# A change to a kernel

A Trainium2 kernel in raw Bass for eight cores. Each change is traced through the code before it is run; then its result is given, and at the end why.

## The inputs

From the reference program:

~~~python
kernel_name = 'mk_prb_d1_jaxref_2048_b0e0e7'
def setup_inputs(seed: int = 0):
    np.random.seed(seed)
    _w = jnp.asarray
    def _L0_attn_setup():
        import jax, jax.numpy as jnp
        import numpy as np
        key = jax.random.key(seed)
        k1, k2, k3, k4 = jax.random.split(key, 4)
        B, S, E, A = (4, 4096, 2048, 2048)
        scale = 1.0 / np.sqrt(E)
        return {'embedded': jax.random.normal(k1, (B, S, E), dtype=jnp.float32), 'Wk': jax.random.normal(k2, (A, E), dtype=jnp.float32) * scale, 'Wq': jax.random.normal(k3, (A, E), dtype=jnp.float32) * scale, 'Wv': jax.random.normal(k4, (A, E), dtype=jnp.float32) * scale}
    _L0_attn_in = _L0_attn_setup()
    def _L0_ffn_setup():
        import jax, jax.numpy as jnp
        import numpy as np
        LHS_BITS = 8
        RHS_BITS = 8
        def fake_quant(x, bits, axes):
            qmax = 2.0 ** (bits - 1) - 1.0
            amax = jnp.max(jnp.abs(x), axis=axes, keepdims=True)
            scale = jnp.where(amax > 0, amax / qmax, jnp.ones_like(amax))
            q = jnp.clip(jnp.round(x / scale), -qmax, qmax) * scale
            return x + jax.lax.stop_gradient(q - x)
        key = jax.random.key(seed)
        k1, k2, k3 = jax.random.split(key, 3)
        B, S, D, F = (4, 2048, 2048, 2048)
        x = jax.random.normal(k1, (B, S, D), dtype=jnp.float32)
        kernel = jax.random.normal(k2, (D, F), dtype=jnp.float32) * (1.0 / np.sqrt(D))
        bias = jax.random.normal(k3, (F,), dtype=jnp.float32) * 0.02
        return {'x': x, 'kernel': kernel, 'bias': bias}
    _L0_ffn_in = _L0_ffn_setup()
    _d = {
        "L0_attn_embedded": _L0_attn_in["embedded"],
        "L0_attn_Wk": _L0_attn_in["Wk"],
        "L0_attn_Wq": _L0_attn_in["Wq"],
        "L0_attn_Wv": _L0_attn_in["Wv"],
        "L0_ffn_kernel": _L0_ffn_in["kernel"],
        "L0_ffn_bias": _L0_ffn_in["bias"],
    }
    _x0 = _d["L0_attn_embedded"]
    _d["L0_attn_embedded"] = jax.random.normal(jax.random.fold_in(jax.random.key(seed), 1), (4, 4096, 2048), dtype=_x0.dtype)
    del _x0
    return _d
~~~

## The kernel

This version passes the check below. Parts that the changes do not touch are left out, as marked.

~~~python
import math
import numpy as np
from contextlib import ExitStack
import concourse.bass as bass
import concourse.mybir as mybir
from concourse.bass_utils import run_bass_kernel_spmd
F32 = mybir.dt.float32
BF16 = mybir.dt.bfloat16
AF = mybir.ActivationFunctionType
ALU = mybir.AluOpType
AX = mybir.AxisListType
S = 4096
E = 2048
NCH = E // 128
NT = S // 256
NG = NT // 4
RSQ = 1.0 / math.sqrt(E)
MAGIC = 12582912.0
NEGBIG = -1.0e30
LOWEST = -3.0e38
KB = 256
CONST_W = 1232
POOL_W = CONST_W + 203 * KB
ORDER = [("D", 0), ("D", 1), ("F", 0), ("H", 0), ("F", 1), ("D", 2), ("H", 1), ("F", 2), ("D", 3), ("H", 2),
         ("F", 3), ("H", 3)]
P_PLACES = {("D", 1): (0, range(4, 10), (8,)), ("H", 0): (1, range(1, 15), (8,)),
            ("H", 1): (2, range(4, 15), (5, 11)), ("H", 2): (3, range(5, 15), (4, 9, 14))}
PIECES = [(0, 1), (1, 1), (2, 2), (4, 2), (6, 2), (8, 2), (10, 2), (12, 2), (14, 2)]
B_BANKS = (0, 1, 2, 3, 6, 7)
class Names:
    pass
class Mem:
    def __init__(self, pool_h, ps_h):
        self.f = pool_h.ap()
        self.b = pool_h.bitcast(BF16).ap()
        self.ps = ps_h.ap()
        self.psb = ps_h.bitcast(BF16).ap()
        self.off = 0
        self.base = {"X": CONST_W, "Q": CONST_W + 64 * KB, "R": CONST_W + 128 * KB}
    def const(self, n):
        o = self.off
        self.off = o + (n + 3) // 4 * 4
        assert self.off <= CONST_W
        return self.f[:, o:o + n]
    def f32(self, region, kb, n):
        o = self.base[region] + kb * KB
        return self.f[:, o:o + n]
    def bf16(self, region, kb, n):
        o = 2 * (self.base[region] + kb * KB)
        return self.b[:, o:o + n]
    def bank(self, b, n=512):
        return self.ps[:, 512 * b:512 * b + n]
    def bankb(self, b, n=1024):
        return self.psb[:, 1024 * b:1024 * b + n]
def buffers(m):
# ... lines 56 to 59 left out
    v.identb = m.b[:, 2 * o:2 * o + 128]
    v.srow = m.const(NT)
# ... lines 62 to 71 left out
    v.scales = [m.const(4), m.const(4)]
    v.rcb = [m.const(256), m.const(256)]
# ... lines 74 to 80 left out
    v.m = [m.bf16("X", 4 * e, E) for e in range(16)]
    v.x = [m.f32("R", 32 + 8 * k, E) for k in range(3)]
    v.xnb = [m.bf16("R", 56 + 4 * k, E) for k in range(2)]
    v.nxb = [m.bf16("R", 64 + 4 * k, E) for k in range(2)]
    v.xnT = [m.bf16("R", 16 * k, 4 * E) for k in range(2)]
    v.fk = [m.f32("R", 32 + 16 * k, 2 * E) for k in range(2)]
    v.scb = m.f32("R", 64, E)
    v.stage = [m.bf16("R", 72 + k, 512) for k in range(3)]
    v.nk = m.bf16("Q", 0, 16 * E)
    v.bqb = m.f32("R", 32, E)
    v.nxl = [m.bf16("R", 8 * k, 2 * E) for k in range(2)]
    v.y = [m.f32("R", 40 + 8 * k, E) for k in range(2)]
    v.nyb = [m.bf16("R", 56 + 4 * k, E) for k in range(2)]
    v.xo = [m.f32("X", 32 + 8 * k, E) for k in range(2)]
    v.xob = [m.bf16("X", 48 + 4 * k, E) for k in range(2)]
    v.xoT = m.bf16("X", 56, 2 * E)
# ... lines 97 to 105 left out
def semaphores(sem):
    s = Names()
    s.ident = sem("ident_loaded")
    s.identb = sem("identb_loaded")
# ... lines 110 to 114 left out
    s.xnT = [sem("xnT%d_loaded" % k) for k in range(2)]
    s.fk = [sem("fk%d_loaded" % k) for k in range(2)]
    s.bias = sem("bias_loaded")
    s.rows = sem("rows_bounced")
    s.nxl = [sem("nx%d_loaded" % k) for k in range(2)]
    s.xo = [sem("xother%d_loaded" % k) for k in range(2)]
    s.xoT = sem("xnT_other_loaded")
    s.masks = sem("masks_loaded")
    s.ring = [sem("ring%d_loaded" % k) for k in range(4)]
    s.ringw = [sem("ring%d_wv_loaded" % k) for k in range(4)]
    s.qp = [sem("qp%d_loaded" % k) for k in range(2)]
    s.xf = [sem("xin%d_loaded" % k) for k in range(4)]
    s.ny = [sem("nyin%d_loaded" % k) for k in range(2)]
    s.st = [sem("stage%d_stored" % k) for k in range(3)]
    s.xns = [sem("xn%d_stored" % k) for k in range(2)]
    s.nxs = [sem("nx%d_stored" % k) for k in range(2)]
    s.xto = sem("xnT_own_stored")
    s.xtx = sem("xnT_other_stored")
    s.nys = [sem("ny%d_stored" % k) for k in range(2)]
# ... lines 134 to 136 left out
    s.pB = sem("pe_q_jobs")
    s.pC = sem("pe_ffn_jobs")
    s.pD = sem("pe_score_jobs")
    s.pE = sem("pe_p_transposed")
    s.pF = sem("pe_pv_items")
    s.pH = sem("pe_out_jobs")
    s.pmx = sem("pe_max_transposed")
    s.aM = sem("act_m_evicted")
    s.aQ = sem("act_q_evicted")
    s.asd = sem("act_root")
    s.axn = sem("act_xn_cast")
    s.anx = sem("act_nx_cast")
    s.ank = sem("act_nk_cast")
    s.aon = sem("act_other_normalised")
    s.any = sem("act_ny_cast")
    s.aexp = sem("act_exp")
# ... lines 153 to 161 left out
    s.dsc = sem("dve_scales")
# ... lines 163 to 173 left out
def score_jobs(G):
    return [(b, j) for b in range(2 * G + 2) for j in range(4) if b <= 2 * G or j >= 2]
def score_jobs_before(G):
    return sum(len(score_jobs(g)) for g in range(G))
def p_groups(G):
    return [(j, b) for j in range(4) for b in range(2 * G + 1 + j // 2)]
def p_groups_before(G):
    return sum(len(p_groups(g)) for g in range(G))
def half_block(G, j, b):
    return j % 2 == 0 and b == 2 * G + j // 2
def home(G, b):
    return b + 2 if G == 1 else b
def exps(G, j):
    last = 2 * G + j // 2
    if j % 2:
        return [(0, last + 1, False)]
    return ([(0, last, False)] if last else []) + [(last, 1, True)]
def exps_until(G, j):
    n = sum(len(exps(g, i)) for g in range(G) for i in range(4))
    return n + sum(len(exps(G, i)) for i in range(j + 1))
def pv_items(G):
    nb = 2 * G + 2
    return [(es, b, min(4, nb - b)) for es in range(4) for b in range(0, nb, 4)]
def pv_items_before(G):
    return sum(len(pv_items(g)) for g in range(G))
def ring_items(s):
    items = []
    released = [None] * 4
    uses = {}
    def add(stage, G, part, done):
        r = len(items)
        z = (0, 1, 2, 0, 1, 3)[r] if r < 6 else (2, 0, 1, 3)[(r - 6) % 4]
        loaded = (s.ringw if stage == "H" else s.ring)[z]
        uses[(stage == "H", z)] = uses.get((stage == "H", z), 0) + 1
        items.append((stage, G, part, z, loaded, 32 * uses[(stage == "H", z)], released[z]))
        released[z] = done
    for stage, G in ORDER:
        if stage == "D":
            jobs = score_jobs(G)
            for b in range(2 * G + 2):
                done = 1 + max(i for i, job in enumerate(jobs) if job[0] == b)
                add("D", G, b, (s.pD, score_jobs_before(G) + done))
        elif stage == "F":
            for i, part in enumerate(pv_items(G)):
                add("F", G, part, (s.pF, pv_items_before(G) + i + 1))
        else:
            for a in range(4):
                add("H", G, a, (s.pH, 16 * G + 4 * a + 4))
    return items
def p_places(stage, G):
    if (stage, G) not in P_PLACES:
        return {}, None
    Ge, jobs, chunks = P_PLACES[(stage, G)]
    spots = [(i, c) for i in jobs for c in chunks]
    n = len(p_groups(Ge))
    assert len(spots) >= n
    return {spot: k for k, spot in enumerate(spots[:n])}, Ge
def pv_copied(s, G, c):
    return (s.dF, c + 1) if G == 0 else (s.aF, 16 * (G - 1) + c + 1)
def job_banks():
    jobs, slabs, nxt = {}, {}, 0
    for stage, G in ORDER:
        if stage == "F":
            first = 4 if last < 4 else 0
            for es in range(4):
                slabs[(G, es)] = (first + 4 * es) % 8
            nxt = 0 if slabs[(G, 3)] == 4 else 4
        else:
            for i in range(len(score_jobs(G)) if stage == "D" else 16):
                jobs[(stage, G, i)] = last = nxt
                nxt = (nxt + 1) % 6
    return jobs, slabs
def build_nc():
    nc = bass.Bass("TRN2", target_bir_lowering=False)
    d = Names()
    d.xo = nc.dram_tensor("xo", [NT, 128, E], F32, kind="ExternalInput").ap()
    d.xx = nc.dram_tensor("xx", [NT, 128, E], F32, kind="ExternalInput").ap()
    d.wq0 = nc.dram_tensor("wq0", [128, 16, 1024], F32, kind="ExternalInput").ap()
    d.wq1 = nc.dram_tensor("wq1", [8, 128, 16, 128], F32, kind="ExternalInput").ap()
    d.wk = nc.dram_tensor("wk", [4, 128, 16, 512], F32, kind="ExternalInput").ap()
    d.wv = nc.dram_tensor("wv", [4, 128, 16, 512], F32, kind="ExternalInput").ap()
    d.fker = nc.dram_tensor("fker", [8, 128, 16, 256], F32, kind="ExternalInput").ap()
    d.fbias = nc.dram_tensor("fbias", [1, E], F32, kind="ExternalInput").ap()
    d.masks = nc.dram_tensor("masks", [128, 768], F32, kind="ExternalInput").ap()
    d.ident = nc.dram_tensor("ident", [128, 128], F32, kind="ExternalInput").ap()
    d.out = nc.dram_tensor("out", [NT, 128, E], F32, kind="ExternalOutput").ap()
    d.xnS = nc.dram_tensor("xnS", [S, E], BF16, kind="Internal").ap()
    d.xnTo = nc.dram_tensor("xnTo", [8, 128, 16, 256], BF16, kind="Internal").ap()
    d.xnTx = nc.dram_tensor("xnTx", [8, 128, 16, 256], BF16, kind="Internal").ap()
    d.qpS = nc.dram_tensor("qpS", [4, 128, 16, 512], BF16, kind="Internal").ap()
    d.nxS = nc.dram_tensor("nxS", [NT * 128, E], BF16, kind="Internal").ap()
    d.nyS = nc.dram_tensor("nyS", [NT, 128, E], BF16, kind="Internal").ap()
    d.rowS = nc.dram_tensor("rowS", [2, 8, 2, 128], F32, kind="Internal").ap()
    with ExitStack() as es:
        pool_h = es.enter_context(nc.sbuf_tensor("pool", [128, POOL_W], F32))
        ps_h = es.enter_context(nc.psum_tensor("pspool", [128, 4096], F32))
        m = Mem(pool_h, ps_h)
        u = buffers(m)
        s = semaphores(lambda name: es.enter_context(nc.semaphore(name)))
# ... lines 273 to 276 left out
            def _(e):
                sync_program(e, d, u, s)
            @block.gpsimd
            def _(e):
                gpsimd_program(e, d, u, s)
            @block.tensor
            def _(e):
                tensor_program(e, m, u, s)
            @block.scalar
            def _(e):
                scalar_program(e, d, m, u, s)
            @block.vector
            def _(e):
                vector_program(e, m, u, s)
    return nc
def chunk3(ap, k):
    return ap.rearrange("p (c k) -> p c k", k=k)
def chunk3(ap, k):
    return ap.rearrange("p (c k) -> p c k", k=k)
def ring_load(q, d, u, item):
    stage, G, part, z, loaded, _, released = item
    dst = u.ring[z]
    if released:
        q.wait_ge(released[0], released[1])
    if stage == "D":
        d3 = chunk3(dst, 512)
        q.dma_start(out=d3[:, :, 0:256], in_=d.xnTo[part]).then_inc(loaded, 16)
        q.dma_start(out=d3[:, :, 256:512], in_=d.xnTx[part]).then_inc(loaded, 16)
    elif stage == "F":
        es, b, nb = part
        for h in range(2):
            rows = d.xnS[512 * b + 256 * nb * h:512 * b + 256 * nb * (h + 1), 512 * es:512 * es + 512]
            q.dma_start(out=chunk3(dst[:, 1024 * nb * h:1024 * nb * (h + 1)], 512),
                        in_=rows.rearrange("(k p) e -> p k e", p=128)).then_inc(loaded, 16)
    else:
        for h in range(2):
            q.dma_start(out=chunk3(dst[:, 4096 * h:4096 * h + 4096], 512),
                        in_=d.wv[part, :, 8 * h:8 * h + 8, :]).then_inc(loaded, 16)
def sync_program(q, d, u, s):
    q.dma_start(out=u.identf, in_=d.ident).then_inc(s.ident, 16)
    def load_xnT(G):
        for k in range(2):
            q.wait_ge(s.xns[k], 16 * (2 * G + 2))
        for b in (2 * G, 2 * G + 1):
            for c in range(NCH):
                q.dma_start(out=u.xnT[G % 2][:, 512 * c + 256 * (b % 2):512 * c + 256 * (b % 2) + 256],
                            in_=d.xnS[512 * b:512 * b + 256, 128 * c:128 * c + 128],
                            transpose=True).then_inc(s.xnT[G % 2], 16)
    def store_xnT(G):
        q.wait_ge(s.xnT[G % 2], 512 * (G // 2 + 1))
        for b in (2 * G, 2 * G + 1):
            q.dma_start(out=d.xnTo[b], in_=chunk3(u.xnT[G % 2], 512)[:, :, 256 * (b % 2):256 * (b % 2) + 256]
                        ).then_inc(s.xto, 16)
    def load_nx(k):
        for c in range(NCH):
            q.dma_start(out=u.nxl[k % 2][:, 256 * c:256 * c + 256],
                        in_=d.nxS[256 * k:256 * k + 256, 128 * c:128 * c + 128],
                        transpose=True).then_inc(s.nxl[k % 2], 16)
    def load_other(k):
        for z in range(2):
            q.wait_ge(s.xns[z], 16 * (NT // 2 + k + 1))
        if k:
            q.wait_ge(s.xtx, 16 * k)
        for c in range(NCH):
            q.dma_start(out=u.xoT[:, 256 * c:256 * c + 256],
                        in_=d.xnS[512 * k + 256:512 * k + 512, 128 * c:128 * c + 128],
                        transpose=True).then_inc(s.xoT, 16)
    def load_qp(G):
        q.dma_start(out=u.qo[G % 2], in_=d.qpS[G].rearrange("p c k -> p (c k)")).then_inc(s.qp[G % 2], 16)
    q.wait_ge(s.pA, 48)
    load_xnT(0)
    store_xnT(0)
    q.wait_ge(s.pA, 64)
    load_xnT(1)
    store_xnT(1)
    for G in (2, 3):
        q.wait_ge(s.pB, 16 * (G - 1))
        q.wait_ge(s.xto, 32 * (G - 1))
        load_xnT(G)
        store_xnT(G)
    items = ring_items(s)
    q.wait_ge(s.pB, 48)
    q.wait_ge(s.xto, 96)
    for k in range(2):
        q.wait_ge(s.nxs[k], 128)
    load_nx(0)
    load_nx(1)
    q.wait_ge(s.pB, 64)
    for k in range(3):
        q.wait_ge(s.st[k], 16 * ((63 - k) // 3 + 1))
    q.dma_start(out=u.masks, in_=d.masks).then_inc(s.masks, 16)
    q.wait_ge(s.xto, 128)
    load_qp(0)
    for k in range(NT // 2):
        if k + 2 < NT // 2:
            q.wait_ge(s.pC, 8 * (k + 1))
            load_nx(k + 2)
        load_other(k)
        if k == 5:
            q.wait_ge(s.xtx, 32)
            ring_load(q, d, u, items[0])
            ring_load(q, d, u, items[1])
    q.wait_ge(s.aon, NT)
    ring_load(q, d, u, items[2])
    q.wait_ge(s.pC, 64)
    load_qp(1)
    q.wait_ge(s.xtx, 128)
    for r in range(3, len(items)):
        stage, G, part = items[r][0:3]
        if stage == "D" and part == 0 and G >= 2:
            q.wait_ge(s.pH, 16 * (G - 1))
            load_qp(G)
        if stage != "H":
# ... lines 390 to 394 left out
def gpsimd_program(g, d, u, s):
    def load_wq(e):
        g.dma_start(out=chunk3(u.wq[e], 128), in_=d.wq1[e]).then_inc(s.wq[e], 16)
    def load_wk(q):
        g.dma_start(out=chunk3(u.wk[q % 2], 512), in_=d.wk[q]).then_inc(s.wk[q - 1], 16)
    def load_x(n):
        if n >= 3:
            g.wait_ge(s.anx, n - 2)
        g.dma_start(out=u.x[n % 3], in_=d.xo[n]).then_inc(s.x[n % 3], 16)
    for z, (c, n) in enumerate(PIECES):
        g.dma_start(out=chunk3(u.wk[0][:, 512 * c:512 * (c + n)], 512), in_=d.wk[0, :, c:c + n, :]
                    ).then_inc(s.wk0[z], 16)
        g.dma_start(out=chunk3(u.wq0[:, 1024 * c:1024 * (c + n)], 1024), in_=d.wq0[:, c:c + n, :]
                    ).then_inc(s.wq0[z], 16)
    load_wq(0)
    load_wq(1)
    load_x(0)
    for e in range(2, 8):
        load_wq(e)
    load_wk(1)
    load_x(1)
    load_x(2)
    g.dma_start(out=u.identb, in_=d.ident).then_inc(s.identb, 16)
    g.wait_ge(s.pA, 16)
    load_wk(2)
    for n in range(3, 7):
        load_x(n)
    g.wait_ge(s.pA, 32)
    load_wk(3)
    for n in range(7, NT):
        load_x(n)
    def load_fk(z):
        g.dma_start(out=chunk3(u.fk[z % 2], 256), in_=d.fker[z]).then_inc(s.fk[z % 2], 16)
    g.wait_ge(s.anx, NT)
    load_fk(0)
    for k in range(2):
        g.wait_ge(s.xns[k], 128)
        g.wait_ge(s.nxs[k], 128)
    load_fk(1)
    for z in range(8):
        g.wait_ge(s.dsc, z + 1)
        for t in range(2):
            g.dma_start(out=d.rowS[t, z].rearrange("h p -> p h"), in_=u.scales[z % 2][:, 2 * t:2 * t + 2],
                        allow_slow_non_contiguous=True).then_inc(s.rows, 16)
        g.wait_ge(s.rows, 64 * z + 32)
        for t, dst in ((0, u.scb[:, 256 * z:256 * z + 256]), (1, u.rcb[z % 2])):
            g.dma_start(out=dst, in_=d.rowS[t, z:z + 1].rearrange("o h p -> o (h p)").partition_broadcast(128)
                        ).then_inc(s.rows, 16)
        if 1 <= z and z + 1 < 8:
            g.wait_ge(s.ank, z)
            load_fk(z + 1)
    g.wait_ge(s.ank, 7)
    g.dma_start(out=u.bqb, in_=d.fbias.partition_broadcast(128)).then_inc(s.bias, 16)
    def load_other(n):
        g.dma_start(out=u.xo[n % 2], in_=d.xx[n]).then_inc(s.xo[n % 2], 16)
    g.wait_ge(s.pB, 64)
    load_other(0)
    load_other(1)
# ... lines 453 to 460 left out
    def rows(t, z):
        return t[4 * (z // 4):4 * (z // 4) + 4, :, 512 * (z % 4):512 * (z % 4) + 512].rearrange("j p k -> p j k")
    def load_xf(t):
        g.dma_start(out=chunk3(u.xf[t % 4], 512), in_=rows(d.xo, t)).then_inc(s.xf[t % 4], 16)
    def load_ny(t):
        g.dma_start(out=chunk3(u.ny[t % 2], 512), in_=rows(d.nyS, t)).then_inc(s.ny[t % 2], 16)
# ... lines 467 to 487 left out
    for k in range(4):
        g.wait_ge(s.out[k], 64 if k < 3 else 48)
def tensor_program(t, m, u, s):
    copied = [None] * 8
    def bank_free(b):
        if copied[b]:
            t.wait_ge(copied[b][0], copied[b][1])
    for z, (c0, n) in enumerate(PIECES):
        t.wait_ge(s.wk0[z], 16)
        t.wait_ge(s.wq0[z], 16)
        for c in range(c0, c0 + n):
# ... lines 499 to 502 left out
                    p.then_inc(s.pA, 1)
                    copied[e] = (s.aM, e + 1)
    for i in range(8, 64):
        q, e, b = i // 16, i % 16, i % 8
        bank_free(b)
        if q == 0:
            t.wait_ge(s.wq[e - 8], 16)
# ... lines 510 to 514 left out
            p = t.matmul(m.bank(b), lhs, u.wk[q % 2][:, 512 * c:512 * c + 512], start=c == 0, stop=c == NCH - 1)
        p.then_inc(s.pA, 1)
        copied[b] = (s.aM, i + 1)
    for i in range(64):
        G, e, b = i // 16, i % 16, B_BANKS[i % 6]
        bank_free(b)
        if e == 0:
            t.wait_ge(s.xnT[G % 2], 512 * (G // 2 + 1))
        for c in range(NCH):
            if i == 0 and c == NCH - 1:
                t.wait_ge(s.aM, 64)
            p = t.matmul(m.bank(b), u.m[c][:, 128 * e:128 * e + 128], u.xnT[G % 2][:, 512 * c:512 * c + 512],
                         start=c == 0, stop=c == NCH - 1)
        p.then_inc(s.pB, 1)
        copied[b] = (s.aQ, i + 1)
        if i % 6 == 0 and 6 <= i <= 48:
            z = i // 6 - 1
            if z == 0:
                t.wait_ge(s.ident, 16)
# ... lines 534 to 539 left out
            copied[4 + z % 2] = (s.drd, z + 1)
    t.wait_ge(s.ank, 8)
    for i in range(64):
        n, f, b = i // 4, i % 4, i % 8
        bank_free(b)
        if f == 0 and n % 2 == 0:
            t.wait_ge(s.nxl[n // 2 % 2], 256 * (n // 4 + 1))
        for c in range(NCH):
            p = t.matmul(m.bank(b), u.nxl[n // 2 % 2][:, 256 * c + 128 * (n % 2):256 * c + 128 * (n % 2) + 128],
                         u.nk[:, E * c + 512 * f:E * c + 512 * f + 512], start=c == 0, stop=c == NCH - 1)
        p.then_inc(s.pC, 1)
        copied[b] = (s.dC, i + 1)
    items = ring_items(s)
    job_bank, slab_bank = job_banks()
    r = 0
    def ring_loaded():
        t.wait_ge(items[r][4], items[r][5])
        return u.ring[items[r][3]]
    def transpose_p(G, i):
        j, b = p_groups(G)[i]
        k = p_groups_before(G) + i
        if b == 0:
            t.wait_ge(s.aexp, exps_until(G, j))
        bank_free(6 + k % 2)
        for c in range(2 if half_block(G, j, b) else 4):
            p = t.transpose(m.bankb(6 + k % 2)[:, 128 * c:128 * c + 128],
                            u.sb[:, home(G, b), j, 128 * c:128 * c + 128], u.identb)
        p.then_inc(s.pE, 1)
        copied[6 + k % 2] = (s.aE, k + 1)
    t.wait_ge(s.identb, 16)
    for stage, G in ORDER:
        places, Ge = p_places(stage, G)
        if stage == "D":
# ... lines 573 to 635 left out
def scalar_program(a, d, m, u, s):
    def root(n):
        a.wait_ge(s.dmv, n + 1)
        a.activation(u.small[n % 2][:, 0:1], u.mv[n % 2][:, 1:2], AF.Sqrt, bias=1e-5).then_inc(s.asd, 1)
    def store_xn(src, k, kt):
        a.dma_start(out=d.xnS[128 * kt:128 * kt + 128, :], in_=src).then_inc(s.xns[k % 2], 16)
    def cast_xn(n):
        a.wait_ge(s.dxn, n + 1)
        if n >= 2:
            a.wait_ge(s.xns[n % 2], 16 * (n // 2))
        a.activation(u.xnb[n % 2], u.x[n % 3], AF.Copy).then_inc(s.axn, 1)
        a.wait_ge(s.axn, n + 1)
        store_xn(u.xnb[n % 2], n, 4 * (n // 2) + n % 2)
    def cast_nx(n):
        a.wait_ge(s.dt, n + 1)
        if n >= 2:
            a.wait_ge(s.nxs[n % 2], 16 * (n // 2))
        a.activation(u.nxb[n % 2], u.x[n % 3], AF.Copy, bias=-MAGIC).then_inc(s.anx, 1)
        a.wait_ge(s.anx, n + 1)
        a.dma_start(out=d.nxS[128 * n:128 * n + 128, :], in_=u.nxb[n % 2]).then_inc(s.nxs[n % 2], 16)
    for i in range(64):
        a.wait_ge(s.pA, i + 1)
        a.activation(u.m[i % 16][:, 512 * (i // 16):512 * (i // 16) + 512], m.bank(i % 8), AF.Copy).then_inc(s.aM, 1)
        n = (i - 10) // 3
        if 0 <= n < NT:
            if i % 3 == 1:
                root(n)
            elif i % 3 == 2:
                cast_xn(n)
            else:
                cast_nx(n)
    for i in range(64):
        a.wait_ge(s.pB, i + 1)
        if i >= 3:
            a.wait_ge(s.st[i % 3], 16 * (i // 3))
        a.activation(u.stage[i % 3], m.bank(B_BANKS[i % 6]), AF.Copy).then_inc(s.aQ, 1)
        a.wait_ge(s.aQ, i + 1)
        a.dma_start(out=d.qpS[i // 16, :, i % 16, :], in_=u.stage[i % 3]).then_inc(s.st[i % 3], 16)
        if i % 6 == 1 and 13 <= i <= 55:
            z = (i - 13) // 6
            a.wait_ge(s.dfk, z + 1)
            a.activation(chunk3(u.nk, E)[:, :, 256 * z:256 * z + 256], chunk3(u.fk[z % 2], 256), AF.Copy,
                         bias=-MAGIC).then_inc(s.ank, 1)
    def cast_ny(n):
        a.wait_ge(s.dy, n + 1)
        if n >= 2:
            a.wait_ge(s.nys[n % 2], 16 * (n // 2))
        a.activation(u.nyb[n % 2], u.y[n % 2], AF.Relu, bias=-MAGIC).then_inc(s.any, 1)
        a.wait_ge(s.any, n + 1)
        a.dma_start(out=d.nyS[n], in_=u.nyb[n % 2]).then_inc(s.nys[n % 2], 16)
    def store_other(k):
        a.wait_ge(s.xoT, 256 * (k + 1))
        a.dma_start(out=d.xnTx[k].rearrange("p c k -> p (c k)"), in_=u.xoT).then_inc(s.xtx, 16)
    for n in range(NT):
        if n:
            cast_ny(n - 1)
        root(NT + n)
        a.wait_ge(s.don, n + 1)
        if n >= 2:
            a.wait_ge(s.xns[n % 2], 16 * (NT // 2 + n // 2))
        a.activation(u.xob[n % 2], u.xo[n % 2], AF.Identity, scale=u.small[n % 2][:, 1:2],
                     bias=u.small[n % 2][:, 2:3]).then_inc(s.aon, 1)
        a.wait_ge(s.aon, n + 1)
        store_xn(u.xob[n % 2], n, 4 * (n // 2) + 2 + n % 2)
        if n % 2 and n >= 5:
            store_other((n - 5) // 2)
    cast_ny(NT - 1)
    for k in range(6, 8):
        store_other(k)
    job_bank, slab_bank = job_banks()
    for stage, G in ORDER:
        places, Ge = p_places(stage, G)
# ... lines 708 to 735 left out
def vector_program(v, m, u, s):
    k = 0
    def stats(n, x, loaded, count):
        v.wait_ge(loaded, count)
        for q in range(4):
            p = v.bn_stats(u.st6[n % 2][:, 6 * q:6 * q + 6], x[:, 512 * q:512 * q + 512])
        p.then_inc(s.dbn, 1)
        v.wait_ge(s.dbn, n + 1)
        v.bn_aggr(u.mv[n % 2], u.st6[n % 2]).then_inc(s.dmv, 1)
    def amax_scales(k, am, am2, rec, r127, scale):
        v.scalar_tensor_tensor(am2, am, 0.0, am, op0=ALU.is_equal, op1=ALU.add).then_inc(s.dch, 1)
        v.wait_ge(s.dch, k + 1)
        v.reciprocal(rec, am2).then_inc(s.dch, 1)
        v.tensor_scalar(scale, am2, 1.0 / 127.0, None, op0=ALU.mult)
        v.wait_ge(s.dch, k + 2)
        v.tensor_scalar(r127, rec, 127.0, None, op0=ALU.mult).then_inc(s.dch, 1)
        v.wait_ge(s.dch, k + 3)
        return k + 3
# ... lines 754 to 758 left out
    for n in range(NT):
# ... lines 760 to 767 left out
        v.wait_ge(s.dxn, n + 1)
        v.reduce_max(am, x, axis=AX.X, apply_absolute_value=True).then_inc(s.dch, 1)
        v.wait_ge(s.dch, k + 2)
        k = amax_scales(k + 2, am, am2, rec, r127, u.srow[:, n:n + 1])
        v.wait_ge(s.axn, n + 1)
        v.tensor_scalar(x, x, r127, MAGIC, op0=ALU.mult, op1=ALU.add).then_inc(s.dt, 1)
    def slab_max(z):
        if z == 0:
            for h in range(2):
                v.wait_ge(s.nxs[h], 128)
        v.wait_ge(s.fk[z % 2], 16 * (z // 2 + 1))
        v.tensor_reduce(u.scb[:, 256 * z:256 * z + 256], u.fk[z % 2].rearrange("p (c f) -> p f c", c=16), axis=AX.X,
                        op=ALU.max, apply_absolute_value=True).then_inc(s.dmx, 1)
    def slab_scales(z, k):
        sc = u.scales[z % 2]
        v.wait_ge(s.pmx, z + 1)
        v.tensor_reduce(u.colmax, chunk3(m.bank(4 + z % 2, 256), 128), axis=AX.X, op=ALU.max).then_inc(s.drd, 1)
        v.wait_ge(s.drd, z + 1)
        v.scalar_tensor_tensor(u.colmax, u.colmax, 0.0, u.colmax, op0=ALU.is_equal, op1=ALU.add).then_inc(s.dch, 1)
        v.wait_ge(s.dch, k + 1)
        v.reciprocal(u.colrec, u.colmax).then_inc(s.dch, 1)
        v.tensor_scalar(sc[:, 0:2], u.colmax, 1.0 / 127.0, None, op0=ALU.mult)
        v.wait_ge(s.dch, k + 2)
        v.tensor_scalar(sc[:, 2:4], u.colrec, 127.0, None, op0=ALU.mult).then_inc(s.dsc, 1)
        return k + 2
    def slab_quant(z, k):
        x = chunk3(u.fk[z % 2], 256)
        v.wait_ge(s.rows, 64 * (z + 1))
        v.tensor_tensor(x, x, u.rcb[z % 2].rearrange("p (o f) -> p o f", o=1).broadcast_to([128, 16, 256]),
                        op=ALU.mult).then_inc(s.dch, 1)
        v.wait_ge(s.dch, k + 1)
        v.tensor_scalar(x, x, MAGIC, None, op0=ALU.add).then_inc(s.dfk, 1)
        return k + 1
# ... lines 801 to 813 left out
    v.tensor_scalar(u.bqb, u.bqb, r127, MAGIC, op0=ALU.mult, op1=ALU.add).then_inc(s.dch, 1)
    v.wait_ge(s.dch, k + 1)
    v.tensor_scalar(u.bqb, u.bqb, MAGIC, scale, op0=ALU.subtract, op1=ALU.mult).then_inc(s.dch, 1)
    k += 2
    v.wait_ge(s.ank, 8)
    for n in range(NT):
        y = u.y[n % 2]
        am, am2, rec, ry = (u.ysmall[n % 2][:, i:i + 1] for i in range(4))
        for f in range(4):
            v.wait_ge(s.pC, 4 * n + f + 1)
            if f == 0 and n >= 2:
                v.wait_ge(s.any, n - 1)
            v.scalar_tensor_tensor(y[:, 512 * f:512 * f + 512], m.bank((4 * n + f) % 8), u.srow[:, n:n + 1],
                                   u.scb[:, 512 * f:512 * f + 512], op0=ALU.mult, op1=ALU.mult).then_inc(s.dC, 1)
            if f == 0:
                stats(NT + n, u.xo[n % 2], s.xo[n % 2], 16 * (n // 2 + 1))
# ... lines 830 to 840 left out
        v.tensor_scalar(y, y, ry, MAGIC, op0=ALU.mult, op1=ALU.add).then_inc(s.dy, 1)
    job_bank, slab_bank = job_banks()
    v.wait_ge(s.masks, 16)
    for stage, G in ORDER:
# ... lines 845 to 911 left out
def make_inputs(x, Wk, Wq, Wv, fk, fb):
    B = x.shape[0]
# ... lines 914 to 927 left out
    for core in range(2 * B):
# ... lines 929 to 936 left out
def assemble_out(results, B):
    out = np.empty((B, S, E), dtype=np.float32)
    for core in range(2 * B):
        b, par = core // 2, core % 2
        out[b].reshape(NT, 2, 128, E)[:, par] = np.asarray(results[core]["out"]).reshape(NT, 128, E)
    return out
_NC_CACHE = {}
def kernel(L0_attn_embedded, L0_attn_Wk, L0_attn_Wq, L0_attn_Wv,
           L0_ffn_kernel, L0_ffn_bias):
    x = np.ascontiguousarray(np.asarray(L0_attn_embedded, dtype=np.float32))
    B = x.shape[0]
# ... lines 948 to 960 left out
~~~

## The check

Each version is built for the chip and then run in the instruction-level simulator with its race detector on. The run must end, and the outputs must be finite and agree with the reference within bounds. A version can fail by a data race, a semaphore race, a deadlock, NaN or inf, wrong values, a read of memory that it has not written, or a refusal by the build. The simulator fills memory that was never written with NaN and refuses most reads of bytes that still belong to an earlier tile. The race detector takes semaphore waits and drains, with what follows from them, as order. Queue order serves between TensorE's matmuls and transposes, except in the row-tile case below; on another engine it does not order a compute instruction's write after an earlier compute instruction's read, whatever the distance. It also counts as data races, when nothing orders them, two engines on one PSUM bank and 32-partition quadrant, reads included; two matmuls from different row tiles of one tiling mode into one bank and quadrant; and two Pool instructions in which different Q7 cores both read or both write the same 16 partitions, the cores being counted from each operand's start partition. A wait on an engine's compute instruction covers its earlier compute instructions. Most reads of SBUF or PSUM bytes last written under another tensor's name are refused, padding included.

## Change 1, to the kernel above

~~~diff
--- before.py
+++ after.py
@@ -19,13 +19,14 @@
 NEGBIG = -1.0e30
 LOWEST = -3.0e38
 KB = 256
-CONST_W = 1232
-POOL_W = CONST_W + 203 * KB
+CONST_W = 976
+POOL_W = CONST_W + 204 * KB
 ORDER = [("D", 0), ("D", 1), ("F", 0), ("H", 0), ("F", 1), ("D", 2), ("H", 1), ("F", 2), ("D", 3), ("H", 2),
          ("F", 3), ("H", 3)]
 P_PLACES = {("D", 1): (0, range(4, 10), (8,)), ("H", 0): (1, range(1, 15), (8,)),
             ("H", 1): (2, range(4, 15), (5, 11)), ("H", 2): (3, range(5, 15), (4, 9, 14))}
 PIECES = [(0, 1), (1, 1), (2, 2), (4, 2), (6, 2), (8, 2), (10, 2), (12, 2), (14, 2)]
+XN_JOB = [24 + 38 * n // 15 for n in range(NT)]
 B_BANKS = (0, 1, 2, 3, 6, 7)
 class Names:
     pass
@@ -81,14 +82,16 @@
     v.m = [m.bf16("X", 4 * e, E) for e in range(16)]
     v.x = [m.f32("R", 32 + 8 * k, E) for k in range(3)]
     v.xnb = [m.bf16("R", 56 + 4 * k, E) for k in range(2)]
-    v.nxb = [m.bf16("R", 64 + 4 * k, E) for k in range(2)]
+    v.nxb = m.bf16("R", 64, E)
+    v.nxT = m.bf16("R", 68, E)
+    v.xTs = m.bf16("R", 72, E)
     v.xnT = [m.bf16("R", 16 * k, 4 * E) for k in range(2)]
     v.fk = [m.f32("R", 32 + 16 * k, 2 * E) for k in range(2)]
     v.scb = m.f32("R", 64, E)
     v.stage = [m.bf16("R", 72 + k, 512) for k in range(3)]
     v.nk = m.bf16("Q", 0, 16 * E)
     v.bqb = m.f32("R", 32, E)
-    v.nxl = [m.bf16("R", 8 * k, 2 * E) for k in range(2)]
+    v.nxl = [m.bf16("R", 4 * k, E) for k in range(4)]
     v.y = [m.f32("R", 40 + 8 * k, E) for k in range(2)]
     v.nyb = [m.bf16("R", 56 + 4 * k, E) for k in range(2)]
     v.xo = [m.f32("X", 32 + 8 * k, E) for k in range(2)]
@@ -116,9 +119,8 @@
     s.fk = [sem("fk%d_loaded" % k) for k in range(2)]
     s.bias = sem("bias_loaded")
     s.rows = sem("rows_bounced")
-    s.nxl = [sem("nx%d_loaded" % k) for k in range(2)]
+    s.nxl = [sem("nx%d_loaded" % k) for k in range(4)]
     s.xo = [sem("xother%d_loaded" % k) for k in range(2)]
-    s.xoT = sem("xnT_other_loaded")
     s.masks = sem("masks_loaded")
     s.ring = [sem("ring%d_loaded" % k) for k in range(4)]
     s.ringw = [sem("ring%d_wv_loaded" % k) for k in range(4)]
@@ -127,7 +129,7 @@
     s.ny = [sem("nyin%d_loaded" % k) for k in range(2)]
     s.st = [sem("stage%d_stored" % k) for k in range(3)]
     s.xns = [sem("xn%d_stored" % k) for k in range(2)]
-    s.nxs = [sem("nx%d_stored" % k) for k in range(2)]
+    s.nxs = sem("nxT_stored")
     s.xto = sem("xnT_own_stored")
     s.xtx = sem("xnT_other_stored")
     s.nys = [sem("ny%d_stored" % k) for k in range(2)]
@@ -140,12 +142,14 @@
     s.pE = sem("pe_p_transposed")
     s.pF = sem("pe_pv_items")
     s.pH = sem("pe_out_jobs")
+    s.ptr = sem("pe_transposed")
     s.pmx = sem("pe_max_transposed")
     s.aM = sem("act_m_evicted")
     s.aQ = sem("act_q_evicted")
     s.asd = sem("act_root")
     s.axn = sem("act_xn_cast")
     s.anx = sem("act_nx_cast")
+    s.atr = sem("act_transposes_copied")
     s.ank = sem("act_nk_cast")
     s.aon = sem("act_other_normalised")
     s.any = sem("act_ny_cast")
@@ -261,7 +265,7 @@
     d.xnTo = nc.dram_tensor("xnTo", [8, 128, 16, 256], BF16, kind="Internal").ap()
     d.xnTx = nc.dram_tensor("xnTx", [8, 128, 16, 256], BF16, kind="Internal").ap()
     d.qpS = nc.dram_tensor("qpS", [4, 128, 16, 512], BF16, kind="Internal").ap()
-    d.nxS = nc.dram_tensor("nxS", [NT * 128, E], BF16, kind="Internal").ap()
+    d.nxS = nc.dram_tensor("nxS", [NT, 128, E], BF16, kind="Internal").ap()
     d.nyS = nc.dram_tensor("nyS", [NT, 128, E], BF16, kind="Internal").ap()
     d.rowS = nc.dram_tensor("rowS", [2, 8, 2, 128], F32, kind="Internal").ap()
     with ExitStack() as es:
@@ -315,64 +319,47 @@
 def sync_program(q, d, u, s):
     q.dma_start(out=u.identf, in_=d.ident).then_inc(s.ident, 16)
     def load_xnT(G):
-        for k in range(2):
-            q.wait_ge(s.xns[k], 16 * (2 * G + 2))
+        q.wait_ge(s.xto, 64 * (G + 1))
         for b in (2 * G, 2 * G + 1):
-            for c in range(NCH):
-                q.dma_start(out=u.xnT[G % 2][:, 512 * c + 256 * (b % 2):512 * c + 256 * (b % 2) + 256],
-                            in_=d.xnS[512 * b:512 * b + 256, 128 * c:128 * c + 128],
-                            transpose=True).then_inc(s.xnT[G % 2], 16)
-    def store_xnT(G):
-        q.wait_ge(s.xnT[G % 2], 512 * (G // 2 + 1))
-        for b in (2 * G, 2 * G + 1):
-            q.dma_start(out=d.xnTo[b], in_=chunk3(u.xnT[G % 2], 512)[:, :, 256 * (b % 2):256 * (b % 2) + 256]
-                        ).then_inc(s.xto, 16)
-    def load_nx(k):
-        for c in range(NCH):
-            q.dma_start(out=u.nxl[k % 2][:, 256 * c:256 * c + 256],
-                        in_=d.nxS[256 * k:256 * k + 256, 128 * c:128 * c + 128],
-                        transpose=True).then_inc(s.nxl[k % 2], 16)
-    def load_other(k):
-        for z in range(2):
-            q.wait_ge(s.xns[z], 16 * (NT // 2 + k + 1))
-        if k:
-            q.wait_ge(s.xtx, 16 * k)
-        for c in range(NCH):
-            q.dma_start(out=u.xoT[:, 256 * c:256 * c + 256],
-                        in_=d.xnS[512 * k + 256:512 * k + 512, 128 * c:128 * c + 128],
-                        transpose=True).then_inc(s.xoT, 16)
+            q.dma_start(out=chunk3(u.xnT[G % 2], 512)[:, :, 256 * (b % 2):256 * (b % 2) + 256],
+                        in_=d.xnTo[b]).then_inc(s.xnT[G % 2], 16)
+    def bounce_scales(z):
+        q.wait_ge(s.dsc, z + 1)
+        for h in range(2):
+            q.dma_start(out=d.rowS[h, z].rearrange("h p -> p h"), in_=u.scales[z % 2][:, 2 * h:2 * h + 2],
+                        allow_slow_non_contiguous=True).then_inc(s.rows, 16)
+        q.wait_ge(s.rows, 64 * z + 32)
+        for h, dst in ((0, u.scb[:, 256 * z:256 * z + 256]), (1, u.rcb[z % 2])):
+            q.dma_start(out=dst, in_=d.rowS[h, z:z + 1].rearrange("o h p -> o (h p)").partition_broadcast(128)
+                        ).then_inc(s.rows, 16)
+    def load_nx(n):
+        q.dma_start(out=u.nxl[n % 4], in_=d.nxS[n]).then_inc(s.nxl[n % 4], 16)
     def load_qp(G):
         q.dma_start(out=u.qo[G % 2], in_=d.qpS[G].rearrange("p c k -> p (c k)")).then_inc(s.qp[G % 2], 16)
     q.wait_ge(s.pA, 48)
     load_xnT(0)
-    store_xnT(0)
     q.wait_ge(s.pA, 64)
     load_xnT(1)
-    store_xnT(1)
-    for G in (2, 3):
-        q.wait_ge(s.pB, 16 * (G - 1))
-        q.wait_ge(s.xto, 32 * (G - 1))
-        load_xnT(G)
-        store_xnT(G)
+    for z in range(8):
+        bounce_scales(z)
+        if z in (1, 4):
+            G = 2 if z == 1 else 3
+            q.wait_ge(s.pB, 16 * (G - 1))
+            load_xnT(G)
     items = ring_items(s)
     q.wait_ge(s.pB, 48)
-    q.wait_ge(s.xto, 96)
-    for k in range(2):
-        q.wait_ge(s.nxs[k], 128)
-    load_nx(0)
-    load_nx(1)
+    q.wait_ge(s.nxs, 16 * NT)
+    for n in range(4):
+        load_nx(n)
     q.wait_ge(s.pB, 64)
     for k in range(3):
         q.wait_ge(s.st[k], 16 * ((63 - k) // 3 + 1))
     q.dma_start(out=u.masks, in_=d.masks).then_inc(s.masks, 16)
-    q.wait_ge(s.xto, 128)
     load_qp(0)
-    for k in range(NT // 2):
-        if k + 2 < NT // 2:
-            q.wait_ge(s.pC, 8 * (k + 1))
-            load_nx(k + 2)
-        load_other(k)
-        if k == 5:
+    for n in range(4, NT):
+        q.wait_ge(s.pC, 4 * (n - 3))
+        load_nx(n)
+        if n == 10:
             q.wait_ge(s.xtx, 32)
             ring_load(q, d, u, items[0])
             ring_load(q, d, u, items[1])
@@ -380,9 +367,12 @@
     ring_load(q, d, u, items[2])
     q.wait_ge(s.pC, 64)
     load_qp(1)
-    q.wait_ge(s.xtx, 128)
     for r in range(3, len(items)):
         stage, G, part = items[r][0:3]
+        if r == 5:
+            q.wait_ge(s.xtx, 128)
+            for k in range(2):
+                q.wait_ge(s.xns[k], 256)
         if stage == "D" and part == 0 and G >= 2:
             q.wait_ge(s.pH, 16 * (G - 1))
             load_qp(G)
@@ -406,43 +396,31 @@
                     ).then_inc(s.wk0[z], 16)
         g.dma_start(out=chunk3(u.wq0[:, 1024 * c:1024 * (c + n)], 1024), in_=d.wq0[:, c:c + n, :]
                     ).then_inc(s.wq0[z], 16)
-    load_wq(0)
-    load_wq(1)
-    load_x(0)
-    for e in range(2, 8):
+    for e in range(8):
         load_wq(e)
     load_wk(1)
-    load_x(1)
-    load_x(2)
+    for n in range(3):
+        load_x(n)
     g.dma_start(out=u.identb, in_=d.ident).then_inc(s.identb, 16)
     g.wait_ge(s.pA, 16)
     load_wk(2)
-    for n in range(3, 7):
+    for n in range(3, 6):
         load_x(n)
     g.wait_ge(s.pA, 32)
     load_wk(3)
-    for n in range(7, NT):
+    for n in range(6, NT):
         load_x(n)
     def load_fk(z):
         g.dma_start(out=chunk3(u.fk[z % 2], 256), in_=d.fker[z]).then_inc(s.fk[z % 2], 16)
     g.wait_ge(s.anx, NT)
     load_fk(0)
+    g.wait_ge(s.ptr, 4 * NT)
     for k in range(2):
         g.wait_ge(s.xns[k], 128)
-        g.wait_ge(s.nxs[k], 128)
     load_fk(1)
-    for z in range(8):
-        g.wait_ge(s.dsc, z + 1)
-        for t in range(2):
-            g.dma_start(out=d.rowS[t, z].rearrange("h p -> p h"), in_=u.scales[z % 2][:, 2 * t:2 * t + 2],
-                        allow_slow_non_contiguous=True).then_inc(s.rows, 16)
-        g.wait_ge(s.rows, 64 * z + 32)
-        for t, dst in ((0, u.scb[:, 256 * z:256 * z + 256]), (1, u.rcb[z % 2])):
-            g.dma_start(out=dst, in_=d.rowS[t, z:z + 1].rearrange("o h p -> o (h p)").partition_broadcast(128)
-                        ).then_inc(s.rows, 16)
-        if 1 <= z and z + 1 < 8:
-            g.wait_ge(s.ank, z)
-            load_fk(z + 1)
+    for z in range(2, 8):
+        g.wait_ge(s.ank, z - 1)
+        load_fk(z)
     g.wait_ge(s.ank, 7)
     g.dma_start(out=u.bqb, in_=d.fbias.partition_broadcast(128)).then_inc(s.bias, 16)
     def load_other(n):
@@ -492,6 +470,14 @@
     def bank_free(b):
         if copied[b]:
             t.wait_ge(copied[b][0], copied[b][1])
+    def transpose_tile(src, k):
+        for h in range(2):
+            bank_free(6 + h)
+            for c in range(8):
+                p = t.transpose(m.bankb(6 + h)[:, 128 * c:128 * c + 128],
+                                src[:, 1024 * h + 128 * c:1024 * h + 128 * c + 128], u.identb)
+            p.then_inc(s.ptr, 1)
+            copied[6 + h] = (s.atr, k + h + 1)
     for z, (c0, n) in enumerate(PIECES):
         t.wait_ge(s.wk0[z], 16)
         t.wait_ge(s.wq0[z], 16)
@@ -503,7 +489,7 @@
                     p.then_inc(s.pA, 1)
                     copied[e] = (s.aM, e + 1)
     for i in range(8, 64):
-        q, e, b = i // 16, i % 16, i % 8
+        q, e, b = i // 16, i % 16, i % 6
         bank_free(b)
         if q == 0:
             t.wait_ge(s.wq[e - 8], 16)
@@ -515,11 +501,21 @@
             p = t.matmul(m.bank(b), lhs, u.wk[q % 2][:, 512 * c:512 * c + 512], start=c == 0, stop=c == NCH - 1)
         p.then_inc(s.pA, 1)
         copied[b] = (s.aM, i + 1)
+        if i in XN_JOB:
+            n = XN_JOB.index(i)
+            if n == 0:
+                t.wait_ge(s.identb, 16)
+            t.wait_ge(s.axn, n + 1)
+            transpose_tile(u.xnb[n % 2], 4 * n)
+        if i - 1 in XN_JOB:
+            n = XN_JOB.index(i - 1)
+            t.wait_ge(s.anx, n + 1)
+            transpose_tile(u.nxb, 4 * n + 2)
     for i in range(64):
         G, e, b = i // 16, i % 16, B_BANKS[i % 6]
         bank_free(b)
         if e == 0:
-            t.wait_ge(s.xnT[G % 2], 512 * (G // 2 + 1))
+            t.wait_ge(s.xnT[G % 2], 32 * (G // 2 + 1))
         for c in range(NCH):
             if i == 0 and c == NCH - 1:
                 t.wait_ge(s.aM, 64)
@@ -527,7 +523,7 @@
                          start=c == 0, stop=c == NCH - 1)
         p.then_inc(s.pB, 1)
         copied[b] = (s.aQ, i + 1)
-        if i % 6 == 0 and 6 <= i <= 48:
+        if i % 6 == 1 and 7 <= i <= 49:
             z = i // 6 - 1
             if z == 0:
                 t.wait_ge(s.ident, 16)
@@ -540,15 +536,20 @@
             copied[4 + z % 2] = (s.drd, z + 1)
     t.wait_ge(s.ank, 8)
     for i in range(64):
-        n, f, b = i // 4, i % 4, i % 8
+        n, f, b = i // 4, i % 4, i % 6
         bank_free(b)
-        if f == 0 and n % 2 == 0:
-            t.wait_ge(s.nxl[n // 2 % 2], 256 * (n // 4 + 1))
+        if f == 0:
+            t.wait_ge(s.nxl[n % 4], 16 * (n // 4 + 1))
         for c in range(NCH):
-            p = t.matmul(m.bank(b), u.nxl[n // 2 % 2][:, 256 * c + 128 * (n % 2):256 * c + 128 * (n % 2) + 128],
+            p = t.matmul(m.bank(b), u.nxl[n % 4][:, 128 * c:128 * c + 128],
                          u.nk[:, E * c + 512 * f:E * c + 512 * f + 512], start=c == 0, stop=c == NCH - 1)
         p.then_inc(s.pC, 1)
         copied[b] = (s.dC, i + 1)
+        if f == 1 and n >= 1:
+            t.wait_ge(s.aon, n)
+            transpose_tile(u.xob[(n - 1) % 2], 64 + 2 * (n - 1))
+    t.wait_ge(s.aon, NT)
+    transpose_tile(u.xob[(NT - 1) % 2], 64 + 2 * (NT - 1))
     items = ring_items(s)
     job_bank, slab_bank = job_banks()
     r = 0
@@ -566,7 +567,6 @@
                             u.sb[:, home(G, b), j, 128 * c:128 * c + 128], u.identb)
         p.then_inc(s.pE, 1)
         copied[6 + k % 2] = (s.aE, k + 1)
-    t.wait_ge(s.identb, 16)
     for stage, G in ORDER:
         places, Ge = p_places(stage, G)
         if stage == "D":
@@ -639,40 +639,58 @@
         a.activation(u.small[n % 2][:, 0:1], u.mv[n % 2][:, 1:2], AF.Sqrt, bias=1e-5).then_inc(s.asd, 1)
     def store_xn(src, k, kt):
         a.dma_start(out=d.xnS[128 * kt:128 * kt + 128, :], in_=src).then_inc(s.xns[k % 2], 16)
+    def copy_transposed(dst, k):
+        for h in range(2):
+            a.wait_ge(s.ptr, k + h + 1)
+            a.activation(dst[:, 8 * h:8 * h + 8, :], chunk3(m.bankb(6 + h), 128), AF.Copy).then_inc(s.atr, 1)
+        a.wait_ge(s.atr, k + 2)
     def cast_xn(n):
         a.wait_ge(s.dxn, n + 1)
         if n >= 2:
+            a.wait_ge(s.ptr, 4 * (n - 2) + 2)
             a.wait_ge(s.xns[n % 2], 16 * (n // 2))
         a.activation(u.xnb[n % 2], u.x[n % 3], AF.Copy).then_inc(s.axn, 1)
         a.wait_ge(s.axn, n + 1)
         store_xn(u.xnb[n % 2], n, 4 * (n // 2) + n % 2)
     def cast_nx(n):
         a.wait_ge(s.dt, n + 1)
-        if n >= 2:
-            a.wait_ge(s.nxs[n % 2], 16 * (n // 2))
-        a.activation(u.nxb[n % 2], u.x[n % 3], AF.Copy, bias=-MAGIC).then_inc(s.anx, 1)
-        a.wait_ge(s.anx, n + 1)
-        a.dma_start(out=d.nxS[128 * n:128 * n + 128, :], in_=u.nxb[n % 2]).then_inc(s.nxs[n % 2], 16)
+        if n:
+            a.wait_ge(s.ptr, 4 * n)
+        a.activation(u.nxb, u.x[n % 3], AF.Copy, bias=-MAGIC).then_inc(s.anx, 1)
     for i in range(64):
         a.wait_ge(s.pA, i + 1)
-        a.activation(u.m[i % 16][:, 512 * (i // 16):512 * (i // 16) + 512], m.bank(i % 8), AF.Copy).then_inc(s.aM, 1)
-        n = (i - 10) // 3
-        if 0 <= n < NT:
-            if i % 3 == 1:
-                root(n)
-            elif i % 3 == 2:
-                cast_xn(n)
-            else:
-                cast_nx(n)
+        a.activation(u.m[i % 16][:, 512 * (i // 16):512 * (i // 16) + 512], m.bank(i if i < 8 else i % 6),
+                     AF.Copy).then_inc(s.aM, 1)
+        if i in XN_JOB:
+            n = XN_JOB.index(i)
+            if n:
+                a.wait_ge(s.xto, 16 * n)
+            copy_transposed(chunk3(u.xTs, 128), 4 * n)
+            a.dma_start(out=d.xnTo[n // 2, :, :, 128 * (n % 2):128 * (n % 2) + 128],
+                        in_=chunk3(u.xTs, 128)).then_inc(s.xto, 16)
+        if i - 1 in XN_JOB:
+            n = XN_JOB.index(i - 1)
+            if n:
+                a.wait_ge(s.nxs, 16 * n)
+            copy_transposed(chunk3(u.nxT, 128), 4 * n + 2)
+            a.dma_start(out=d.nxS[n], in_=u.nxT).then_inc(s.nxs, 16)
+        if i + 3 in XN_JOB:
+            root(XN_JOB.index(i + 3))
+        if i + 2 in XN_JOB:
+            cast_xn(XN_JOB.index(i + 2))
+        if i + 1 in XN_JOB:
+            cast_nx(XN_JOB.index(i + 1))
     for i in range(64):
         a.wait_ge(s.pB, i + 1)
+        if i == 0:
+            a.wait_ge(s.xto, 16 * NT)
         if i >= 3:
             a.wait_ge(s.st[i % 3], 16 * (i // 3))
         a.activation(u.stage[i % 3], m.bank(B_BANKS[i % 6]), AF.Copy).then_inc(s.aQ, 1)
         a.wait_ge(s.aQ, i + 1)
         a.dma_start(out=d.qpS[i // 16, :, i % 16, :], in_=u.stage[i % 3]).then_inc(s.st[i % 3], 16)
-        if i % 6 == 1 and 13 <= i <= 55:
-            z = (i - 13) // 6
+        if i % 6 == 2 and 14 <= i <= 56:
+            z = (i - 14) // 6
             a.wait_ge(s.dfk, z + 1)
             a.activation(chunk3(u.nk, E)[:, :, 256 * z:256 * z + 256], chunk3(u.fk[z % 2], 256), AF.Copy,
                          bias=-MAGIC).then_inc(s.ank, 1)
@@ -683,25 +701,28 @@
         a.activation(u.nyb[n % 2], u.y[n % 2], AF.Relu, bias=-MAGIC).then_inc(s.any, 1)
         a.wait_ge(s.any, n + 1)
         a.dma_start(out=d.nyS[n], in_=u.nyb[n % 2]).then_inc(s.nys[n % 2], 16)
-    def store_other(k):
-        a.wait_ge(s.xoT, 256 * (k + 1))
-        a.dma_start(out=d.xnTx[k].rearrange("p c k -> p (c k)"), in_=u.xoT).then_inc(s.xtx, 16)
+    def other_transposed(n):
+        if n % 2 == 0 and n:
+            a.wait_ge(s.xtx, 16 * (n // 2))
+        copy_transposed(chunk3(u.xoT, 256)[:, :, 128 * (n % 2):128 * (n % 2) + 128], 64 + 2 * n)
+        if n % 2:
+            a.dma_start(out=d.xnTx[n // 2].rearrange("p c k -> p (c k)"), in_=u.xoT).then_inc(s.xtx, 16)
     for n in range(NT):
         if n:
             cast_ny(n - 1)
         root(NT + n)
         a.wait_ge(s.don, n + 1)
         if n >= 2:
+            a.wait_ge(s.ptr, 64 + 2 * (n - 1))
             a.wait_ge(s.xns[n % 2], 16 * (NT // 2 + n // 2))
         a.activation(u.xob[n % 2], u.xo[n % 2], AF.Identity, scale=u.small[n % 2][:, 1:2],
                      bias=u.small[n % 2][:, 2:3]).then_inc(s.aon, 1)
         a.wait_ge(s.aon, n + 1)
         store_xn(u.xob[n % 2], n, 4 * (n // 2) + 2 + n % 2)
-        if n % 2 and n >= 5:
-            store_other((n - 5) // 2)
+        if n:
+            other_transposed(n - 1)
     cast_ny(NT - 1)
-    for k in range(6, 8):
-        store_other(k)
+    other_transposed(NT - 1)
     job_bank, slab_bank = job_banks()
     for stage, G in ORDER:
         places, Ge = p_places(stage, G)
@@ -773,8 +794,8 @@
         v.tensor_scalar(x, x, r127, MAGIC, op0=ALU.mult, op1=ALU.add).then_inc(s.dt, 1)
     def slab_max(z):
         if z == 0:
-            for h in range(2):
-                v.wait_ge(s.nxs[h], 128)
+            v.wait_ge(s.ptr, 4 * NT)
+            v.wait_ge(s.nxs, 16 * NT)
         v.wait_ge(s.fk[z % 2], 16 * (z // 2 + 1))
         v.tensor_reduce(u.scb[:, 256 * z:256 * z + 256], u.fk[z % 2].rearrange("p (c f) -> p f c", c=16), axis=AX.X,
                         op=ALU.max, apply_absolute_value=True).then_inc(s.dmx, 1)
@@ -823,7 +844,7 @@
             v.wait_ge(s.pC, 4 * n + f + 1)
             if f == 0 and n >= 2:
                 v.wait_ge(s.any, n - 1)
-            v.scalar_tensor_tensor(y[:, 512 * f:512 * f + 512], m.bank((4 * n + f) % 8), u.srow[:, n:n + 1],
+            v.scalar_tensor_tensor(y[:, 512 * f:512 * f + 512], m.bank((4 * n + f) % 6), u.srow[:, n:n + 1],
                                    u.scb[:, 512 * f:512 * f + 512], op0=ALU.mult, op1=ALU.mult).then_inc(s.dC, 1)
             if f == 0:
                 stats(NT + n, u.xo[n % 2], s.xo[n % 2], 16 * (n // 2 + 1))
~~~

### Trace

1. The hunks in order.
- Constants: `CONST_W` 1232→976, `POOL_W` 204 KB units past it, new `XN_JOB`.
- Buffers: `nxb` single at R64, `nxT` at R68, `xTs` at R72, `nxl` four 4 KB slots.
- Semaphores: `nxl` by four, `nxs` single, `s.xoT` gone, `ptr` and `atr` new; `nxS` becomes [NT,128,E].
- Sync: transposing DMAs become plain loads, `bounce_scales` moves here, ring waits move.
- Pool: load order, `fk` waits, bounce removed.
- TensorE: `transpose_tile` into banks 6 and 7, phase A and C jobs on `i % 6`, max transposes at `i % 6 == 1`.
- ScalarE: PSUM copies, stores of `xnTo`, `nxS`, `xnTx`, new waits.
- VectorE: `slab_max` waits, bank `% 6`.

2. Space. Before: 1232+203·256 = 53200 floats. After: 976+204·256 = 53200, so 212800 bytes, the same. R now holds 76 units; `xTs` takes 72..76 and ends at the edge. Constants that the printed lines let one count: identity 128+64 (from the shape of `ident` and the `identb` slice), `srow` 16, scales 8, `rcb` 512, in all 728. The remaining constants lie in left-out lines of `buffers`, so whether they fit in the other 248 is not visible.

3. `XN_JOB` by hand: 24, 26, 29, 31, 34, 36, 39, 41, 44, 46, 49, 51, 54, 56, 59, 62. Gaps are 2 or 3, so `i in XN_JOB` and `i - 1 in XN_JOB` never hold together, and the last nx falls at job 63, inside the loop. Each tile adds 2+2 to `ptr`: xn gives 4n+1, 4n+2, nx gives 4n+3, 4n+4; total 64. ScalarE copies in the same order, so `atr` matches.

4. Banks in phase A. Jobs 0..7 use banks 0..7; from 8, `i % 6`. ScalarE reads `m.bank(i if i < 8 else i % 6)`: job 8 is bank 2 on both sides, and TensorE waits `aM` 3 first. The first transpose into bank 6 meets `copied[6]`, set from `(s.aM, e + 1)` = 7. Afterwards `copied[6 + h] = (s.atr, k + h + 1)` separates ScalarE's read from the next write. Eight 128-column bf16 blocks make 2048 bytes, one bank, with unit steps and even runs, which the Trainium skill gives as the form in which a 2-byte transpose lands at its own addresses.

5. Can phase A lock? Around n=0,1 ScalarE runs: i=21 `root(0)`; 22 `cast_xn(0)`; 23 `root(1)`, `cast_nx(0)`; 24 copy xn 0, `cast_xn(1)`; 25 copy nx 0, `cast_nx(1)`. `root(1)` now precedes `cast_nx(0)`, and needs `dmv` 2, VectorE's stats of tile 1, which need x1, loaded freely. In general x(n+1) waits `anx` n-1, met by `cast_nx(n-2)`, earlier. `cast_nx(1)` waits `ptr` 4, which TensorE gives after job 25 with `anx` 1 in hand. Pool: `load_x(5)` waits `anx` 3 (i=28), then `pA` 32, then `wk(3)` for job 48 and x6 for `root(6)` at i=36. The last, n=15: casts at 60 and 61, copies at 62 and 63. No cycle.

6. Reuse of `xnb`, `nxb`, `xTs`, `nxT`. `cast_xn(n)` waits `ptr` 4(n-2)+2 and the `xns` store. `cast_nx(n)` waits `ptr` 4n, exactly the nx transposes of n-1. Copies wait `xto` 16n and `nxs` 16n, so each of those semaphores has one store in flight. Is `xTs` overwritten by `stage` at R72? `a.wait_ge(s.xto, 16 * NT)` precedes the first stage write. `fk[1]` covers `xnb` and waits `ptr` 64 and `xns` 128; `scb` covers `nxb` and `nxT`, behind `ptr` 64 and `nxs` 256.

7. Sync loads. `load_xnT(G)` waits `xto` 64(G+1), which is tiles up to 4G+3, the tokens of blocks 2G and 2G+1; two DMAs give 32, as TensorE waits. Layout: `xnTo[n//2, :, :, 128*(n%2):...]` holds element by chunk by token, as the old transposes produced. G=2 waits `pB` 16; G=3 waits `pB` 32, after bounce 4. Does bounce 4 hold back job 48? It needs the max transpose at i=31, with `fk(4)` behind `ank` 3 at ScalarE i=26; both come before 48. `nxl` at R0..16 is loaded after `pB` 48, when `xnT[0]` is finished.

8. `rows` in `bounce_scales`. Could increments of bounce z+1 meet VectorE's wait for z? The old waits on `ank` z only covered quant z-1, so they did not separate these either; the order rests on `dsc`, posted by VectorE, whose slab loop is in left-out lines. `rcb` z+2 follows `dsc` z+3, hence `slab_max(z+2)`, hence `fk(z+2)`, hence `ank` z+1, so quant z has finished. Moving the issuer to sync keeps the bounce's own waits, on `dsc` and `rows`.

9. Phase B offsets. Max transposes at 7, 13, ..., 49 give z 0..7; ScalarE casts at 14, ..., 56 keep the distance of 7. The old banks 4 and 5 are clean by the `aM` 64 wait inside job 0.

10. Phase C. TensorE and VectorE both use `% 6`. `load_nx(n)` waits `pC` 4(n-3), which ends tile n-4. After job 4n+1, TensorE waits `aon` n, given in ScalarE iteration n-1; that needs `don` n of VectorE tile n-1 (its line is left out), and no job beyond. ScalarE iteration n copies tile n-1 after `ptr` 64+2(n-1)+2. `xob` is rewritten after `ptr` 64+2(n-1), covering tile n-2, and after its store. First trip n=1: k=64, bank 6 freed by `aQ`. Last: `aon` 16, k=94, `ptr` and `atr` end at 96. `xoT` waits `xtx` 16·(n//2) before each even copy. No lock.

11. Ring loads lose the early `xtx` 128. Items 3 and 4 read `xnTx[1]` and `xnTx[2]`. Are these stored? Sync has waited `aon` 16; before that ScalarE ran `other_transposed(12)` with its `xtx` 96 wait, so blocks 0..5 have landed. Item 5, ring slot 3, waits `xtx` 128 and `xns` 256 on both, which cover the `xob` readers. F items, from 6 on, read `xnS` behind the same `xns` 256. Items 0 and 1 now start after `pC` 28 instead of 48; what slots 0 and 1 overlie is left out. `xnTo` is covered by `xto` 256.

12. Identity: TensorE waits `identb` 16 at n=0 and Pool issues that load with no wait ahead of it. The removed later wait is thereby covered.

13. Weighing. Every new access traced has a wait. The riskiest is the single `nxb`, rewritten by ScalarE while TensorE may still read it; `a.wait_ge(s.ptr, 4 * n)` closes it. The remaining doubt is the unseen constant total against 976 and the unseen ring addresses. The forecast is that the version passes.

Verdict before the run: it passes the check (chance of passing: 83 in 100).

### Result

The version passed the check. It also gave the right result on a Trainium2 chip.

## Why change 1 passed

A near version failed with a data race:

~~~text
RaceCondition: Single-core race (core 0)
WRITE(pool) without proper synchronization with prior op READ(pool) that updates xnT_own_stored to 256, but this WRITE only waited on xnT_own_stored >= 240. The prior op is SDMA packets on HWDGE queue of Activation (qActDynamicHW) engines 0,1,2,3,4,5,6,7,8,9,10,11,12,13,14,15 (#46 on engine 0).
Prior Instruction I-9527 : ACT DMACopy out=[dt.bfloat16@xnTo_set+3670144:[[256, 2048], [1, 1], [1, 128]]] in=[dt.bfloat16@pool_set+104352:[[106400, 128], [128, 16], [1, 128]]] queue=qActDynamicHW mode=Copy oob_is_err=True cce_op=AluOpType.bypass single_packet=False ant_dge_precooked=False  update:S[xnT_own_stored]+=16
[cut]
~~~

From that version to this one:

~~~diff
--- before.py
+++ after.py
@@ -683,4 +683,6 @@
     for i in range(64):
         a.wait_ge(s.pB, i + 1)
+        if i == 0:
+            a.wait_ge(s.xto, 16 * NT)
         if i >= 3:
             a.wait_ge(s.st[i % 3], 16 * (i // 3))
~~~

The likeliest break is the new `v.xTs = m.bf16("R", 72, E)`. It fills R72 to R76, and `v.stage` has slots at R72, R73 and R74. In the kernel before the change nothing else printed lay there: `nxb` ended at R72.

ScalarE copies each transposed xn tile into `xTs` and stores it with `.then_inc(s.xto, 16)`. Its wait `16 * n` precedes tile n, so the last one, n = 15, waits for 240, and the store of tile 15 brings the count to 256. ScalarE starts phase B after `pB` 1, which through `xnT[0]` needs only `xto` 64. The only other printed wait for `xto` 256 is sync's, in `load_xnT(3)`, after `pB` 32.

The added `a.wait_ge(s.xto, 16 * NT)` at i = 0 supplies 256 before ScalarE first writes `stage`. The near version lacks exactly these two lines. Its prior read starts at pool element 104352, that is 2·(976 + 128·256 + 72·256), the start of `xTs`; its output offset 3670144 is block 7 plus 128, tile 15. The printed part of the message does not name the writer. In the printed lines only ScalarE waits for `xto` 240, and after the store of tile 15 its first write to these bytes is the `stage` activation at i = 0. The deciding rule comes from the skill page: on a DMA's own semaphore, only the full increment shows that all its data has landed. Issue order on ScalarE does not give that. The near version was not run on the chip.

The trace in hindsight. Step 6 decided it: it asked whether `stage` overwrites `xTs` and closed that with `a.wait_ge(s.xto, 16 * NT)`, the line whose absence failed the near version. Step 13 ranked the single `nxb` as riskiest instead; that place is also closed, by `ptr` 4n.

Recounted and right: the `XN_JOB` list, 53200 floats, 728 for the constants counted in step 2, `ptr` and `atr` totals of 64 and 96, and `xtx` 96 ahead of items 3 and 4. Steps 2, 8, 10 and 11 leaned on left-out lines: the constant total, the slab loop, `don` and the ring addresses. The pass settles that the constants fit in 976 and that the check finds no race in those places.

To carry over. When a change gives a DMA-stored staging buffer an address that a later phase reuses, check that the writer of the later phase waits for the last store's full count: a wait of `16 * n` inside the loop stops one store short.
